# A change to a kernel

A Trainium2 kernel in raw Bass. Each change is traced through the code before it is run; then its result is given, and at the end why.

## The inputs

From the reference program:

~~~python
kernel_name = 'mk_adaln_d1_jaxref_r8_900f2b'
~~~

The reference program's inputs, by name, type and shape:

~~~text
L0_attn_x: float32 [8, 512, 128]
L0_attn_W_in: float32 [384, 128]
L0_attn_W_zxbcdt: float32 [772, 128]
L0_attn_conv_w: float32 [512, 4]
L0_attn_conv_b: float32 [512]
L0_attn_dt_bias: float32 [4]
L0_attn_A_log: float32 [4]
L0_attn_D_param: float32 [4]
L0_attn_norm_pre_w: float32 [128]
L0_attn_norm_gated_w: float32 [256]
L0_attn_W_out: float32 [128, 256]
L0_ffn_w_router: float32 [128, 8]
L0_ffn_w1: float32 [8, 128, 512]
L0_ffn_b1: float32 [8, 512]
L0_ffn_w2: float32 [8, 512, 128]
L0_ffn_b2: float32 [8, 128]
L0_c: float32 [8, 128]
L0_wmod: float32 [128, 768]
~~~

## The kernel

This version passes the check below. Parts that the changes do not touch are left out, as marked.

~~~python
import numpy as np
import concourse.bass as bass
from concourse import mybir
from contextlib import ExitStack
P = 128
F32 = mybir.dt.float32
ALU = mybir.AluOpType
ACT = mybir.ActivationFunctionType
AX = mybir.AxisListType.X
EPS = 1e-5
BIG = 1.0e30
WHOLE = 12582912.0
TOPK = 2
I32, U32 = mybir.dt.int32, mybir.dt.uint32
def wait(eng, sem, value):
    if isinstance(value, int) and value <= 0:
        return
    eng.wait_ge(sem, value)
def slots(eng, n, lag, body):
    for s in range(lag):
        body(s)
    with eng.Fori(lag, n) as s:
        body(s)
    for s in range(n, n + lag):
        body(s)
def few_slots(n, ahead, lag, body):
    for s in range(-ahead, n + lag):
        body(s, s % 2)
def inside(i, n):
    return not isinstance(i, int) or 0 <= i < n
def build(nc, x, W_in, W_z, conv_w, conv_b, dt_bias, A_log, D_param, norm_pre_w, norm_gated_w, W_out,
          w_router, w1, b1, w2, b2, c_in, wmod, consts, out):
    NB, T, D = x.shape
    NC = T // P
    NT = NB * NC
    NX = norm_gated_w.shape[0] // P
    DI = NX * P
    NH = A_log.shape[0]
    HD = DI // NH
    NBLK = NX + 2
    KC = conv_w.shape[1]
    NE, _, HID = w1.shape
    NK = HID // P
    XB0, DT0 = DI, DI + NBLK * P
    assert D == P and T == 512
    NTOK = NB * T
    RING = 8
    TILES = TOPK * NT + NE - 1
    C = layout(NB, NC, NE, TILES)
    h2_d = nc.dram_tensor("second_layernorm_rows", [NTOK, P], F32, kind="Internal").ap()
    res_d = nc.dram_tensor("expert_results", [TOPK * NTOK + TILES * P, P], F32, kind="Internal").ap()
    acs_d = nc.dram_tensor("summed_decay_rows", [NT * NH, P], F32, kind="Internal").ap()
    mod_d = nc.dram_tensor("modulation_rows", [2, NB, P], F32, kind="Internal").ap()
    with ExitStack() as ctx:
        def sb(name, shape, dt=F32):
            return ctx.enter_context(nc.sbuf_tensor(name, shape, dt))
        def pb(name, shape, dt=F32):
            return ctx.enter_context(nc.psum_tensor(name, shape, dt))
        def sem(name):
            return ctx.enter_context(nc.semaphore(name))
        x_sb = sb("x_sb", [P, NB, NC, P])
        hold = sb("hold", [P, 2 * NB * T])
        qT = hold[:, 0:NB * T].rearrange("p (b t) -> p b t", b=NB)
        hT = hold[:, NB * T:2 * NB * T].rearrange("p (b t) -> p b t", b=NB)
        res = hold[:, 0:2 * NB * T].rearrange("p (b k c d) -> p b k c d", k=TOPK, c=NC, d=P)
        w1_sb = sb("w1_sb", [P, NE, HID])
# ... lines 67 to 73 left out
        NR = NE * NK + NBLK + NX + 1 + NB
# ... lines 75 to 115 left out
        t1, t2, sq, rb = (big[:, i, :] for i in range(4, 8))
        hq = sb("hq", [P, 2, 2, T])
        xbcT = sb("xbcT", [P, 2, NBLK, T])
        wz_nat = xbcT[:, 0, 0:2, :].rearrange("p k (a d) -> p (k a) d", d=P)[:, 0:NX + NBLK, :]
        wmod_sb = xbcT[:, 1, 0:2, :].rearrange("p k t -> p (k t)")[:, 0:6 * P]
        acc = [big[:, j, :] for j in range(4)]
        cth = [sb("cth_a", [P, T])[:, :], sb("cth_b", [P, T])[:, :]]
        acsB = [big[:, 4, :], big[:, 5, :]]
        E4 = [big[:, 6, :], big[:, 7, :]]
        M4 = [sb("M4a", [P, NH * P]), sb("M4b", [P, NH * P])]
        xB = sb("xB", [P, NC, DI + P])
        Gm = sb("Gm", [P, P])
        xdt = sb("xdt", [P, 2, DI])
        xdec = sb("xdec", [P, 2, DI])
        xD = sb("xD", [P, 2, DI])
        zth = sb("zth", [P, 2, DI])
        zs = sb("zs", [P, 2, DI])
        yo = sb("yo", [P, DI])
        yd = sb("yd", [P, DI])
        ys = sb("ys", [P, DI])
        yz = sb("yz", [P, 2, DI])
        junk = sb("junk", [P, DI])
        ynT = sb("ynT", [P, 2, DI])
        gbd = hq[:, 0, :, :].rearrange("p a (b d) -> p (a b) d", d=P)
        wout_nat = zs[:, 0, :]
        dtT = zth[0:NB * NH, :, :].rearrange("p i d -> p (i d)")
        dts = xB[:, 0:2, :].rearrange("p c d -> p (c d)").rearrange("p (i n) -> p i n", i=6)
        state = sb("state", [P, 2, DI])
# ... lines 144 to 148 left out
        h2T = M4
        shB, scB = (xbcT[:, 0, 2 * i:2 * i + 2, :].rearrange("p k (a d) -> p (k a) d", d=P) for i in range(2))
        NP = 2 * NC
        NA = NT * NE
        def routed(i):
            return hold[:, i * NA:(i + 1) * NA].rearrange("p (a e) -> p a e", e=NE)
# ... lines 155 to 173 left out
        E_ = cth[0][:, 0:TILES]
        tb, tsel = (cth[1][:, i * TILES:(i + 1) * TILES] for i in range(2))
        tbT = cth[1][0:TILES, 2 * TILES:2 * TILES + P]
        t_exp = sb("t_exp", [1, TILES], I32)
        src_ix = sb("src_ix", [P, TILES], U32)
# ... lines 179 to 182 left out
        gT = big[:, 6:8, :]
        xtT = yz[:, 0, :].rearrange("p (i d) -> p i d", i=2)
        b1c = sb("b1c", [P, 4, NK])
        b2c = M4[0][:, :].rearrange("p (i d) -> p i d", i=4)
        yt = M4[1][:, :].rearrange("p (i d) -> p i d", i=4)
        bank = [pb(f"bank{i}", [P, 512]) for i in range(8)]
# ... lines 189 to 191 left out
        s_one, s_pre, s_prd, s_pra = sem("memsets_done"), sem("prep_pe"), sem("prep_dve"), sem("prep_act")
        s_gd, s_gm, s_ge = sem("gate_diag"), sem("gate_mm"), sem("gate_evac")
        s_ag = sem("stats_combined")
        s_st, s_stc, s_rs, s_rl2 = sem("stats_part"), sem("stats_done"), sem("rstd_ready"), sem("rstf_step")
        a_xh, a_T, a_ev, a_q, a_qr = sem("a_normalised"), sem("a_transposed"), sem("a_modulated"), sem("a_q"), sem("a_q_rot")
        a_t1, a_t2, a_rp, a_sq, a_n = sem("a_t1"), sem("a_t2"), sem("a_roped"), sem("a_squared"), sem("a_meansq")
        a_ln, a_ex, a_h = sem("a_ln"), sem("a_rms"), sem("a_h")
        a_d, a_de, a_dT, a_dc = sem("a_dt"), sem("a_dt_evac"), sem("a_dt_T"), sem("a_dt_done")
        s_da, s_dv, s_dp = sem("dt_act"), sem("dt_dve"), sem("dt_pe")
        s_hq = [sem("hq_even"), sem("hq_odd")]
        b_cv, b_acc, b_tap, b_tp, b_cth, b_cs = (sem("b_conv_proj"), sem("b_conv_first"), sem("b_conv_tap"),
                                                 sem("b_conv_sum"), sem("b_conv_tanh"), sem("b_conv_out"))
        b_T, b_Te, b_E, b_z, b_th, b_zs = (sem("b_T"), sem("b_T_evac"), sem("b_E"),
                                                      sem("b_z"), sem("b_z_tanh"), sem("b_zs"))
        b_St = sem("b_St")
        b_GS, b_Gm, b_M, b_xdt, b_xdec, b_xD = (sem("b_GS"), sem("b_Gm"), sem("b_M"), sem("b_xdt"), sem("b_xdec"), sem("b_xD"))
        b_sd, b_S, b_Y, b_yo, b_yd, b_ys, b_yz, b_ss = (sem("b_sdec"), sem("b_state"), sem("b_Y"), sem("b_yo"), sem("b_yd"),
                                                        sem("b_ysum"), sem("b_yz"), sem("b_ss"))
        b_rg, b_yT, b_yTe, b_O, b_xo, b_x2 = (sem("b_rg"), sem("b_yT"), sem("b_yT_evac"), sem("b_out"), sem("b_xo"),
                                             sem("b_x2"))
        s_acs, s_acT, s_acE, s_acD = sem("decay_sums"), sem("decay_sums_turned"), sem("decay_rows"), sem("decay_rows_stored")
# ... lines 213 to 235 left out
        LAG_Y, LAG_T, LAG_O = 2, 3, 4
        CONV0, CONV1, CONV_T, CONV2 = -7, -6, -5, -4
        def at(b, par, c, lag):
            db, cc = (c - lag) // NC, (c - lag) % NC
            b2 = b + db
            if not inside(b2, NB):
                return None
            return NC * b2 + cc, b2, (par + db) % 2, cc
        EARLY = NBLK
        def late(i):
            return None if i is None or (isinstance(i[0], int) and i[0] < EARLY) else i
        def run_b(slot, drain):
            def batch(b, par):
                for c in range(NC):
                    slot(b, par, c)
# ... lines 251 to 260 left out
        def phase_b(eng, slot, drain):
            for batch in run_b(slot, drain):
                with eng.Fori(1, NB // 2 - 1) as j:
                    batch(2 * j, 0)
                    batch(2 * j + 1, 1)
        def tiles(eng, stage):
            for u in range(-RING, RING):
                stage(u, u % RING)
            rounds = TILES // RING - 1
            with eng.Fori(1, rounds) as j:
                for u in range(RING):
                    stage(RING * j + u, u)
            for t in range(RING * rounds, TILES + RING):
                stage(t, t % RING)
        def tile(t, u, lag):
            return (t - lag, (u - lag) % RING) if inside(t - lag, TILES) else None
        def nth(t, u, ring):
            return t // ring if isinstance(t, int) else (t - u) * (RING // ring) // RING + u // ring
        def by_head(ap):
            return ap.rearrange("p (h q) -> p h q", h=NH)
        def per_head(ap, n):
            return ap.unsqueeze(2).broadcast_to([P, NH, n])
        def tokens(ap, b):
            return ap[:, bass.ds(b, 1), :].rearrange("p b t -> p (b t)")
        def chunk(ap, k):
            return ap[:, :, :, :].rearrange("p b c d -> p (b c) d")[:, bass.ds(k, 1), :].rearrange("p a d -> p (a d)")
        @block.sync
        def _(sp):
            for dst, src in ((cst[:, 0:3 * P], consts[:, 0:3 * P]), (rows[R_B1:R_CB, :], b1.rearrange("e (k p) -> (e k) p", p=P)),
                             (rows[R_CB:R_NG, :], conv_b.rearrange("(k p) -> k p", p=P)),
                             (rows[R_NG:R_NP, :], norm_gated_w.rearrange("(k p) -> k p", p=P)),
                             (rows[R_NP:R_C, :], norm_pre_w.rearrange("(k p) -> k p", p=P)),
                             (rows[R_C:NR, :], c_in)):
                sp.dma_start(dst, src).then_inc(s_cst, 16)
            for b in range(NB):
                sp.dma_start(x_sb[:, b, :, :], x[b, :, :].rearrange("(c p) d -> p c d", p=P)).then_inc(s_x[b], 16)
            sp.dma_start(cst[:, 3 * P:], consts[:, 3 * P:]).then_inc(s_cst2, 16)
            sp.wait_ge(s_x[NB - 1], 16)
            sp.dma_start(w1_sb[:, :, :], w1.rearrange("e d h -> d e h")).then_inc(s_moe, 16)
            sp.dma_start(w2_sb[:, :, :, :], w2.rearrange("e (k p) d -> p e k d", p=P)).then_inc(s_moe, 16)
            sp.dma_start(b2B[:, :, :], b2.rearrange("(a e) d -> a e d", a=1).broadcast_to([P, NE, P])).then_inc(s_moe, 16)
            sp.wait_ge(s_one, 1)
            sp.dma_start(wrz[:, NB * NE:(NB + 1) * NE], w_router).then_inc(s_moe, 16)
            sp.wait_ge(a_h, NB)
            sp.wait_ge(s_ge, NB)
            def fetch(b, par):
                wait(sp, b_z, NC * (b - 1))
                wait(sp, b_O, NC * (b - 1))
                for i, src in enumerate((hT, qT)):
                    sp.dma_start(hq[:, par, i, :], tokens(src, b)).then_inc(s_hq[par], 16)
            def spread(k, par):
                wait(sp, b_gap, k - 1)
                sp.dma_start(acsB[par], acs_d[bass.ds(NH * k, NH), :].rearrange("(a h) l -> a (h l)", a=1).broadcast_to([P, NH * P])
                             ).then_inc(b_row[par], 16)
            def batch_rows(b):
                for c in range(2, NC + 2):
                    spread(NC * b + c, c % 2)
            for par in range(2):
                fetch(par, par)
            sp.wait_ge(s_acE, 1)
            sp.dma_start(acs_d, acsT[:, :]).then_inc(s_acD, 16)
            sp.wait_ge(s_acD, 16)
            for par in range(2):
                spread(par, par)
            batch_rows(0)
            batch_rows(1)
            with sp.Fori(1, NB // 2 - 1) as j:
                for par in range(2):
                    fetch(2 * j + par, par)
                    batch_rows(2 * j + par)
            fetch(NB - 2, 0)
            batch_rows(NB - 2)
            fetch(NB - 1, 1)
            for c in range(2, NC):
                spread(NC * (NB - 1) + c, c % 2)
            sp.wait_ge(s_md, 16)
            sp.wait_ge(b_Y, NC * (NB - 1))
            for i, dst in enumerate((shB, scB)):
                sp.dma_start(dst, mod_d[i:i + 1, :, :].broadcast_to([P, NB, P])).then_inc(s_mb, 16)
            for g in range(NB // 2):
                sp.wait_ge(c_xm, 2 * g + 2)
                sp.dma_start(h2_d[g * NP * P:(g + 1) * NP * P, :].rearrange("(b p c) d -> p b (c d)", b=2, c=NC),
                             xm[g % 2].rearrange("p (b n) -> p b n", b=2)).then_inc(c_h2[g], 16)
# ... lines 344 to 355 left out
        def _(act):
            act.preload_act_table_set("natural_log_exp_and_others")
            for dst, src in ((win[:, :], W_in[0:P, :]),
                             (wmod_sb[:, :], wmod), (small[:, 0:NH], dt_bias.rearrange("(a h) -> a h", a=1)),
                             (small[:, NH:2 * NH], A_log.rearrange("(a h) -> a h", a=1)),
# ... lines 361 to 363 left out
                             (cw[:, :, :], conv_w.rearrange("(k p) t -> p k t", p=P))):
                act.dma_start(dst, src).then_inc(s_wts, 16)
            act.wait_ge(s_prd, 1)
            nc.scalar.activation(siluc[:, 0, :], cols[:, R_C:NR], ACT.Exp, scale=-1.0).then_inc(s_pra, 1)
# ... lines 368 to 376 left out
            def conv_first(n, j):
                act.wait_ge(b_cv, n + 1)
                wait(act, b_cs, n - 3)
                nc.scalar.activation(acc[j], bank[j % 2][:, :], ACT.Identity, scale=cwh[:, j, KC - 1:KC],
                                     bias=cbh[:, j:j + 1]).then_inc(b_acc, 1)
            def gates(b):
                act.wait_ge(s_gm, b + 1)
                o = bank[g_bank[b % 2]]
                for k in range(NX):
                    nc.scalar.activation(woB[:, b, k, :], o[:, k * P:(k + 1) * P], ACT.Copy,
                                         scale=cols[:, R_NG + k:R_NG + k + 1])
                nc.scalar.activation(gbB[:, b, :], o[:, NX * P:(NX + 1) * P], ACT.Copy).then_inc(s_ge, 1)
            def phase_a(s, par):
                if inside(s - 2, NB):
                    act.wait_ge(a_rp, s - 1)
                    wait(act, a_n, s - 2)
                    nc.scalar.activation(sq, tokens(qT, s - 2), ACT.Square).then_inc(a_sq, 1)
                if inside(s - 3, NB):
                    act.wait_ge(a_n, s - 2)
# ... lines 396 to 419 left out
            def slot(b, par, c):
                if i := at(b, par, c, LAG_Y):
                    k, _, _, cc = i
                    act.wait_ge(b_Y, k + 1)
                    wait(act, b_ys, k)
                    for h in range(NH):
                        head = slice(h * HD, (h + 1) * HD)
                        if cc:
                            ins = nc.scalar.activation(yo[:, head], bank[7][:, DI + h * HD:DI + (h + 1) * HD], ACT.Copy,
                                                       scale=dec[:, 1, bass.ds(NH * k + h, 1)])
                        elif h == 0:
                            ins = nc.scalar.activation(yo[:, :], xB[:, 0, 0:DI], ACT.Copy, scale=0.0)
                    ins.then_inc(b_yo, 1)
                if i := at(b, par, c, 0):
                    k, _, _, cc = i
                    act.wait_ge(b_T, k + 1)
                    wait(act, b_xD, k - 3)
                    wait(act, b_St, k - 3)
                    nc.scalar.activation(xB[:, cc, :], bank[2][:, 0:DI + P], ACT.Copy).then_inc(b_Te, 1)
                if i := at(b, par, c, LAG_T):
                    k, _, _, cc = i
                    act.wait_ge(b_yT, k + 1)
                    wait(act, b_O, k - 1)
                    nc.scalar.activation(ynT[:, cc % 2, :], bank[6][:, 0:DI], ACT.Copy).then_inc(b_yTe, 1)
                    wait(act, b_ms, k - 1)
                    nc.scalar.activation(junk[:, :], yz[:, cc % 2, :], ACT.Square, scale=float(DI) ** -0.5,
                                         accum_out=ss[:, cc % 2, :]).then_inc(b_ss, 1)
                if i := at(b, par, c, 0):
                    k, kb, _, cc = i
                    act.wait_ge(b_row[cc % 2], 16 * (2 * kb + cc // 2 + 1))
                    wait(act, b_M, k - 1)
                    for h in range(NH):
                        ins = nc.scalar.activation(E4[cc % 2][:, h * P:(h + 1) * P], acsB[cc % 2][:, h * P:(h + 1) * P], ACT.Abs,
                                                   bias=nacs[:, bass.ds(NH * k + h, 1)])
                    ins.then_inc(b_gap, 1)
                    act.wait_ge(b_z, k + 1)
                    wait(act, b_zs, k - 1)
                    nc.scalar.activation(zth[:, cc % 2, :], bank[4][:, 0:DI], ACT.Tanh).then_inc(b_th, 1)
                    act.wait_ge(b_gap, k + 1)
                    nc.scalar.activation(E4[cc % 2], E4[cc % 2], ACT.Exp, scale=-1.0).then_inc(b_E, 1)
                if i := at(b, par, c, CONV_T):
                    n, _, _, j = i
                    act.wait_ge(b_tp, n + 1)
                    wait(act, b_cs, n - 1)
                    nc.scalar.activation(cth[j % 2], acc[j], ACT.Tanh).then_inc(b_cth, 1)
                if i := late(at(b, par, c, CONV0)):
                    conv_first(i[0], i[3])
            act.wait_ge(s_dv, 4)
            def second_rstd(n, part):
                act.wait_ge(s_stc, n)
                nc.scalar.activation(lnv[:, part], mv[:, 1, part], ACT.Ln, bias=eps[:, 0:1]).then_inc(s_rl2, 1)
                act.wait_ge(s_rl2, n)
                nc.scalar.activation(rstd[:, part], lnv[:, part], ACT.Exp, scale=-0.5).then_inc(s_rs, 1)
            def columns(g):
                for i in range(2):
                    act.wait_ge(c_T, 2 * g + i + 1)
                    wait(act, c_lg, 2 * g + i - 1)
                    nc.scalar.activation(h2T[i][:, :], bank[i][:, :], ACT.Copy).then_inc(c_ev, 1)
            def drain(i):
                if i == 0:
                    act.preload_act_table_set("natural_log_exp_and_others")
                if i == 1:
                    second_rstd(2, slice(0, NT - NP))
# ... lines 483 to 507 left out
            for b in range(NB):
# ... lines 509 to 512 left out
                ins.then_inc(f_w, 1)
        @block.gpsimd
        def _(pool):
            nc.gpsimd.memset(ones[:, :], 1.0)
            nc.gpsimd.memset(nhalf[:, :], -0.5)
            nc.gpsimd.memset(wdtz[:, :], 0.0)
            nc.gpsimd.memset(wrz[:, 0:NB * NE], 0.0)
            nc.gpsimd.memset(wrz[:, (NB + 1) * NE:], 0.0)
            for e in range(NE):
                nc.gpsimd.memset(desc[:, e:e + 1], float(NE - e))
            nc.gpsimd.memset(eps[:, :], EPS).then_inc(s_one, 1)
            pool.wait_ge(s_prd, 13)
            for dst, g in ((gad, 2), (gbd, 5)):
                ins = nc.gpsimd.tensor_tensor(dst[:, :, :], ident.unsqueeze(1).broadcast_to([P, NB, P]),
                                              mod[:, g, :].unsqueeze(2).broadcast_to([P, NB, P]), ALU.mult)
            ins.then_inc(s_gd, 1)
            def phase_a(s, par):
                if inside(s - 3, NB):
                    pool.wait_ge(a_ex, s - 2)
                    nc.gpsimd.tensor_tensor(tokens(hT, s - 3), tokens(qT, s - 3), rb, ALU.mult).then_inc(a_h, 1)
                if inside(s - 1, NB):
                    pool.wait_ge(a_t2, s)
                    nc.gpsimd.tensor_tensor(tokens(qT, s - 1), t1, t2, ALU.add).then_inc(a_rp, 1)
            few_slots(NB, 1, 4, phase_a)
            pool.wait_ge(s_dv, 6)
            pool.wait_ge(s_prd, 3)
            def slot(b, par, c):
                if i := at(b, par, c, LAG_Y):
                    k, kb, _, cc = i
                    if cc in (1, 2):
                        pool.wait_ge(b_S, (NC - 1) * kb + cc)
                        nc.gpsimd.tensor_tensor(by_head(sdec[:, :]), by_head(state[:, (cc + 1) % 2, :]),
                                                per_head(dec[:, 2, bass.ds(NH * k, NH)], HD), ALU.mult).then_inc(b_sd, 1)
                if i := at(b, par, c, 1):
                    k, kb, _, cc = i
                    xv = by_head(xB[:, cc, 0:DI])
                    pool.wait_ge(b_Te, k + 1)
                    wait(pool, b_Y, k - 1)
                    nc.gpsimd.tensor_tensor(by_head(xdt[:, cc % 2, :]), xv,
                                            per_head(dt_[:, bass.ds(k, 1), :].rearrange("p a h -> p (a h)"), HD),
                                            ALU.mult).then_inc(b_xdt, 1)
                    if cc != NC - 1:
                        wait(pool, b_St, k - 1)
                        nc.gpsimd.tensor_tensor(by_head(xdec[:, cc % 2, :]), xv,
                                                per_head(dtdec[:, bass.ds(k, 1), :].rearrange("p a h -> p (a h)"), HD),
                                                ALU.mult).then_inc(b_xdec, 1)
                    wait(pool, b_yd, k - 1)
                    nc.gpsimd.tensor_tensor(by_head(xD[:, cc % 2, :]), xv, per_head(hb[:, 2 * NH:3 * NH], HD), ALU.mult
                                            ).then_inc(b_xD, 1)
                if i := at(b, par, c, 1):
                    k, _, _, cc = i
                    q = cc % 2
                    pool.wait_ge(b_E, k + 1)
                    pool.wait_ge(b_Gm, k + 1)
                    wait(pool, b_Y, k - 1)
                    nc.gpsimd.tensor_tensor(by_head(M4[q][:, :]), by_head(E4[q]),
                                            Gm[:, :].unsqueeze(1).broadcast_to([P, NH, P]), ALU.mult).then_inc(b_M, 1)
                if i := at(b, par, c, LAG_T):
                    k, _, _, cc = i
                    q = cc % 2
                    pool.wait_ge(b_ss, k + 1)
                    wait(pool, b_rg, k - 1)
                    nc.gpsimd.tensor_tensor(ms[:, q, :], ss[:, q, :], eps[:, :], ALU.add).then_inc(b_ms, 1)
                    pool.wait_ge(b_ms, k + 1)
                    wait(pool, b_xo, k - 1)
                    nc.gpsimd.tensor_tensor(rg[:, q, :], ms[:, q, :], nhalf[:, :], ALU.pow).then_inc(b_rg, 1)
                if i := at(b, par, c, LAG_Y):
                    k, _, _, cc = i
                    pool.wait_ge(b_yd, k + 1)
                    wait(pool, b_yz, k)
                    nc.gpsimd.tensor_tensor(ys[:, :], yo[:, :], yd[:, :], ALU.add).then_inc(b_ys, 1)
            def scale(g):
                for i in range(2):
                    pool.wait_ge(c_xh, 2 * g + i + 1)
                    x3 = xh2[g % 2][:, i * T:(i + 1) * T].rearrange("p (c d) -> p c d", d=P)
                    nc.gpsimd.tensor_tensor(x3, x3, scB[:, 2 * g + i:2 * g + i + 1, :].broadcast_to([P, NC, P]), ALU.mult
                                            ).then_inc(c_sx, 1)
            def drain(i):
                if i == 2:
                    pool.wait_ge(s_mb, 32)
                if i in (2, 3):
                    scale(i - 2)
            phase_b(pool, slot, drain)
            scale(NB // 2 - 2)
            scale(NB // 2 - 1)
            pool.wait_ge(s_cst2, 16)
            for g in range(TOPK * NT // 8):
                half = slice(8 * (g % 2), 8 * (g % 2) + 8)
                pool.wait_ge(t_tile, g + 1)
                nc.gpsimd.tensor_tensor(istile[:, half, :], istile[:, half, :],
                                        cst[:, C["ids"]][:, 8 * g:8 * g + 8].unsqueeze(2).broadcast_to([P, 8, TILES]), ALU.mult
                                        ).then_inc(t_num, 1)
            for g in range(NB // 2):
                pool.wait_ge(c_h2[g], 16)
            pool.wait_ge(t_src, 1)
            AHEAD = 4
            for t in range(TILES + AHEAD):
                if t < TILES:
                    wait(pool, e_T, t - RING + 1)
                    nc.gpsimd.indirect_dma_start(xt[:, t % RING, :], None, h2_d,
                                                 bass.IndirectOffsetOnAxis(src_ix[:, t:t + 1], 0)).then_inc(e_ld[t % RING], 16)
                if t >= AHEAD:
                    n = t - AHEAD
                    pool.wait_ge(e_y, n + 1)
                    nc.gpsimd.indirect_dma_start(res_d, bass.IndirectOffsetOnAxis(dst_ix[:, n:n + 1], 0), yt[:, n % 4, :], None
                                                 ).then_inc(e_sc[n % 4], 16)
            for b in range(NB):
                pool.wait_ge(f_sum, b + 1)
                nc.gpsimd.tensor_tensor(res[:, b, 1, :, :], res[:, b, 0, :, :], gbB[:, b:b + 1, :].broadcast_to([P, NC, P]),
                                        ALU.mult).then_inc(f_gb, 1)
        @block.vector
        def _(dve):
            X_FIRST = NB // 2 + 1
            dve.wait_ge(s_pre, 1)
            nc.vector.tensor_copy(cols[:, :], bank[0][:, 0:NR]).then_inc(s_prd, 1)
            def stats(b):
                for c in range(NC):
                    ins = nc.vector.bn_stats(st6[:, bass.ds(NC * b + c, 1), :].rearrange("p a m -> p (a m)"),
                                             x_sb[:, bass.ds(b, 1), c, :].rearrange("p b d -> p (b d)"))
                ins.then_inc(s_st, 1)
# ... lines 633 to 700 left out
            def normalise(b, xh):
                for c in range(NC):
                    ins = nc.vector.tensor_scalar(xh[:, c * P:(c + 1) * P],
                                                  x_sb[:, bass.ds(b, 1), c, :].rearrange("p b d -> p (b d)"),
                                                  mv[:, 0, bass.ds(NC * b + c, 1)],
                                                  rstd[:, bass.ds(NC * b + c, 1)], ALU.subtract, ALU.mult)
                return ins
            dve.wait_ge(s_rs, 1)
            def conv_taps(n, j):
                dve.wait_ge(b_acc, n + 1)
                for t in range(1, KC):
                    ins = nc.vector.scalar_tensor_tensor(out=acc[j][:, t:T], in0=bank[j % 2][:, 0:T - t],
                                                         scalar=cwh[:, j, KC - 1 - t:KC - t], in1=acc[j][:, t:T],
                                                         op0=ALU.mult, op1=ALU.add)
                    if t < KC - 1:
                        ins.then_inc(b_tap, 1)
                        dve.wait_ge(b_tap, (KC - 2) * n + t)
                ins.then_inc(b_tp, 1)
            dve.wait_ge(s_cst2, 16)
            def phase_a(s, par):
                if inside(s + 1, NB):
                    wait(dve, a_T, s)
                    normalise(s + 1, xh[:, 1 - par, :]).then_inc(a_xh, 1)
                if inside(s - 1, NB):
                    dve.wait_ge(a_q, s)
                    wait(dve, a_rp, s - 1)
                    nc.vector.tensor_tensor(t1, bank[1][:, :], ropeC, ALU.mult).then_inc(a_t1, 1)
                    dve.wait_ge(a_qr, s)
                    nc.vector.tensor_tensor(t2, bank[2][:, :], ropeS, ALU.mult).then_inc(a_t2, 1)
                if inside(s - NB - 1, EARLY):
                    conv_taps(s - NB - 1, s - NB - 1)
# ... lines 732 to 745 left out
            def link(ins):
                chain[0] += 1
                ins.then_inc(s_link, 1)
                dve.wait_ge(s_link, chain[0])
# ... lines 750 to 770 left out
            dve.wait_ge(s_dv, 6)
            def tap(i, t):
                n, _, _, j = i
                if t == 1:
                    dve.wait_ge(b_acc, n + 1)
                else:
                    dve.wait_ge(b_tap, (KC - 2) * n + t - 1)
                nc.vector.scalar_tensor_tensor(out=acc[j][:, t:T], in0=bank[j % 2][:, 0:T - t],
                                               scalar=cwh[:, j, KC - 1 - t:KC - t], in1=acc[j][:, t:T],
                                               op0=ALU.mult, op1=ALU.add).then_inc(b_tap if t < KC - 1 else b_tp, 1)
            def slot(b, par, c):
                conv = late(at(b, par, c, CONV1))
                if i := at(b, par, c, CONV2):
                    n, bw, wpar, j = i
                    dve.wait_ge(b_cth, n + 1)
                    wait(dve, b_T if j < NX else b_GS, NC * (bw - 1))
                    if j == NX + 1:
                        wait(dve, b_Y, NC * (bw - 1))
                    nc.vector.scalar_tensor_tensor(out=xbcT[:, wpar, j, :], in0=cth[j % 2], scalar=1.0, in1=acc[j],
                                                   op0=ALU.add, op1=ALU.mult).then_inc(b_cs, 1)
                if i := at(b, par, c, 1):
                    k, _, _, cc = i
                    dve.wait_ge(b_GS, k + 1)
                    wait(dve, b_M, k)
                    nc.vector.tensor_tensor(Gm[:, :], bank[5][:, 0:P], triI, ALU.mult).then_inc(b_Gm, 1)
                if conv:
                    tap(conv, 1)
                if i := at(b, par, c, 1):
                    k, _, _, cc = i
                    q = cc % 2
                    dve.wait_ge(b_th, k + 1)
                    wait(dve, b_yz, k - 1)
                    nc.vector.scalar_tensor_tensor(out=zs[:, q, :], in0=zth[:, q, :], scalar=1.0, in1=bank[4][:, 0:DI],
                                                   op0=ALU.add, op1=ALU.mult).then_inc(b_zs, 1)
                if i := at(b, par, c, LAG_Y):
                    k, kb, _, cc = i
                    dve.wait_ge(b_Y, k + 1)
                    wait(dve, b_ys, k)
                    dve.wait_ge(b_xD, k + 1)
                    dve.wait_ge(b_yo, k + 1)
                    nc.vector.tensor_tensor(yd[:, :], bank[7][:, 0:DI], xD[:, cc % 2, :], ALU.add).then_inc(b_yd, 1)
                if conv:
                    tap(conv, 2)
                if i := at(b, par, c, LAG_Y):
                    k, kb, _, cc = i
                    if cc != NC - 1:
                        dve.wait_ge(b_St, k + 1)
                    if cc == 0:
                        nc.vector.tensor_copy(state[:, 0, :], bank[5][:, P:P + DI]).then_inc(b_S, 1)
                    elif cc != NC - 1:
                        dve.wait_ge(b_sd, (NC - 2) * kb + cc)
                        nc.vector.tensor_tensor(state[:, cc % 2, :], sdec[:, :], bank[5][:, P:P + DI], ALU.add).then_inc(b_S, 1)
                if conv:
                    tap(conv, 3)
                if i := at(b, par, c, LAG_Y):
                    k, _, _, cc = i
                    q = cc % 2
                    dve.wait_ge(b_ys, k + 1)
                    wait(dve, b_yT, k - 1)
                    wait(dve, b_ss, k - 1)
                    nc.vector.tensor_tensor(yz[:, q, :], ys[:, :], zs[:, q, :], ALU.mult).then_inc(b_yz, 1)
                if i := at(b, par, c, LAG_O):
                    k, _, _, cc = i
                    dve.wait_ge(b_O, k + 1)
                    dve.wait_ge(b_rg, k + 1)
                    nc.vector.scalar_tensor_tensor(out=xo[:, :], in0=bank[6][:, 2 * P:3 * P], scalar=rg[:, cc % 2, 0:1],
                                                   in1=chunk(x_sb, k), op0=ALU.mult, op1=ALU.add).then_inc(b_xo, 1)
                if i := at(b, par, c, LAG_O + 1):
                    k, _, _, cc = i
                    dve.wait_ge(b_x2, k + 1)
# ... lines 841 to 846 left out
            def norm(g):
                wait(dve, c_xm, 2 * g - 2)
                for i in range(2):
                    normalise(2 * g + i, xh2[g % 2][:, i * T:(i + 1) * T]).then_inc(c_xh, 1)
            def shift(g):
                for i in range(2):
                    b, part = 2 * g + i, slice(i * T, (i + 1) * T)
                    dve.wait_ge(c_sx, b + 1)
                    wait(dve, c_T, b - 3)
                    if g > 1:
                        dve.wait_ge(c_h2[g - 2], 16)
                    nc.vector.tensor_tensor(xm[g % 2][:, part].rearrange("p (c d) -> p c d", d=P),
                                            xh2[g % 2][:, part].rearrange("p (c d) -> p c d", d=P),
                                            shB[:, b:b + 1, :].broadcast_to([P, NC, P]), ALU.add).then_inc(c_xm, 1)
            def drain(i):
                if i == 0:
                    mean_var(2, slice(0, NT - NP), NB + NT - NP)
                if i == 2:
                    dve.wait_ge(s_rs, 2)
                    norm(0)
                if i == 3:
                    norm(1)
                    dve.wait_ge(s_mb, 32)
                    shift(0)
# ... lines 871 to 879 left out
            def link(ins):
                nlink[0] += 1
                ins.then_inc(c_link, 1)
                dve.wait_ge(c_link, nlink[0])
            def bc(a):
                return a.unsqueeze(2).broadcast_to([P, a.shape[1], NE])
            def per_expert(a, n):
                return a.unsqueeze(1).broadcast_to([P, n, NE])
            def first_of(src, i):
                link(nc.vector.tensor_reduce(top[:, i, :], src, AX, ALU.max))
                link(nc.vector.tensor_tensor(eq, src, bc(top[:, i, :]), ALU.is_equal))
                link(nc.vector.tensor_tensor(eq, eq, per_expert(desc[:, :], NT), ALU.mult))
                link(nc.vector.tensor_reduce(pick[:, :], eq, AX, ALU.max))
                link(nc.vector.tensor_tensor(oh[:, i, :, :], eq, bc(pick[:, :]), ALU.is_equal))
# ... lines 894 to 997 left out
        def _(pe):
# ... lines 999 to 1015 left out
            def conv_proj(n, b, j):
                wait(pe, b_tp, n - 1)
                nc.tensor.matmul(bank[j % 2][:, :], wzT[:, XB0 + j * P:XB0 + (j + 1) * P], tokens(hT, b),
                                 start=True, stop=True).then_inc(b_cv, 1)
            def gates(b):
                if b == 0:
                    pe.wait_ge(s_gd, 1)
                wait(pe, s_ge, b - 1)
                o = bank[g_bank[b % 2]]
                for k in range(NX):
                    nc.tensor.matmul(o[:, k * P:(k + 1) * P], wout_nat[:, k * P:(k + 1) * P], gad[:, b, :], start=True, stop=True)
                nc.tensor.matmul(o[:, NX * P:(NX + 1) * P], ones[:, :], gbd[:, b, :], start=True, stop=True).then_inc(s_gm, 1)
            def phase_a(s, par):
# ... lines 1029 to 1044 left out
                if inside(s - 4, NB):
                    pe.wait_ge(a_h, s - 3)
                    nc.tensor.matmul(bank[4][0:NB * NH, :], wdtz[:, (NB - s + 4) * NH:(2 * NB - s + 4) * NH],
                                     tokens(hT, s - 4), start=(s == 4), stop=(s == NB + 3)).then_inc(a_d, 1)
                if inside(s - 1, NB):
                    gates(s - 1)
# ... lines 1051 to 1062 left out
            dA = dtA[:, :, :].rearrange("p a h -> p (a h)")
            for i, m in enumerate((triS, triI, ones[:, :])):
                mm = nc.tensor.matmul(bank[5][:, i * NT * NH:(i + 1) * NT * NH], m, dA, start=True, stop=True)
            mm.then_inc(s_dp, 1)
            pe.wait_ge(s_acs, 1)
            nc.tensor.transpose(bank[4][:, 0:P], acs[:, :], ident).then_inc(s_acT, 1)
            def slot(b, par, c):
                if i := at(b, par, c, LAG_Y):
                    k, kb, kpar, cc = i
                    q = cc % 2
                    pe.wait_ge(b_M, k + 1)
                    pe.wait_ge(b_xdt, k + 1)
                    wait(pe, b_yd, k)
                    for h in range(NH):
                        mm = nc.tensor.matmul(bank[7][:, h * HD:(h + 1) * HD], M4[q][:, h * P:(h + 1) * P],
                                              xdt[:, q, h * HD:(h + 1) * HD], start=True, stop=True)
                    if cc:
                        pe.wait_ge(b_S, (NC - 1) * kb + cc)
                        mm = nc.tensor.matmul(bank[7][:, DI:2 * DI], xbcT[:, kpar, NX + 1, cc * P:(cc + 1) * P],
                                              state[:, (cc + 1) % 2, :], start=True, stop=True)
                    mm.then_inc(b_Y, 1)
                    wait(pe, b_Gm, k + 1)
                    wait(pe, b_S, (NC - 1) * kb + cc)
                    if cc != NC - 1:
                        pe.wait_ge(b_xdec, (NC - 1) * kb + cc + 1)
                        mm = nc.tensor.matmul(bank[5][:, P:P + DI], xB[:, cc, DI:DI + P], xdec[:, q, :], start=True, stop=True)
                        mm.then_inc(b_St, 1)
                    else:
                        pe.sem_inc(b_St, 1)
                if i := at(b, par, c, 1):
                    k, kb, kpar, cc = i
                    wait(pe, b_Gm, k)
                    tok = slice(cc * P, (cc + 1) * P)
                    nc.tensor.matmul(bank[5][:, 0:P], xbcT[:, kpar, NX, tok], xbcT[:, kpar, NX + 1, tok],
                                     start=True, stop=True).then_inc(b_GS, 1)
                if i := at(b, par, c, 0):
                    k, kb, kpar, cc = i
                    tok = slice(cc * P, (cc + 1) * P)
                    if cc == 0:
                        pe.wait_ge(b_cs, NBLK * (kb + 1))
                    wait(pe, b_Te, k)
                    for i in range(NX + 1):
                        mm = nc.tensor.transpose(bank[2][:, i * P:(i + 1) * P], xbcT[:, kpar, i, tok], ident)
                    mm.then_inc(b_T, 1)
                if i := at(b, par, c, LAG_T):
                    k, _, _, cc = i
                    pe.wait_ge(b_yz, k + 1)
                    wait(pe, b_x2, k - 1)
                    for i in range(NX):
                        mm = nc.tensor.transpose(bank[6][:, i * P:(i + 1) * P], yz[:, cc % 2, i * P:(i + 1) * P], ident)
                    mm.then_inc(b_yT, 1)
                if i := at(b, par, c, 0):
                    k, kb, kpar, cc = i
                    tok = slice(cc * P, (cc + 1) * P)
                    if cc == 0:
                        pe.wait_ge(s_hq[kpar], 16 * kb + 32 - 16 * kpar)
                    wait(pe, b_zs, k)
                    nc.tensor.matmul(bank[4][:, 0:DI], hq[:, kpar, 0, tok], wzT[:, 0:DI], start=True, stop=True).then_inc(b_z, 1)
                if i := late(at(b, par, c, CONV0)):
                    conv_proj(i[0], i[1], i[3])
                if i := at(b, par, c, LAG_O):
                    k, kb, kpar, cc = i
                    nxt = at(b, par, c, LAG_T)
                    pe.wait_ge(b_yTe, k + 2 if nxt else k + 1)
                    if not nxt:
                        wait(pe, b_x2, k)
                    for i in range(NX):
                        nc.tensor.matmul(bank[6][:, 2 * P:3 * P], ynT[:, cc % 2, i * P:(i + 1) * P],
                                         woB[:, bass.ds(kb, 1), i, :].rearrange("p b d -> p (b d)"),
                                         start=(i == 0), stop=(i == NX - 1))
                    nc.tensor.matmul(bank[6][:, 3 * P:4 * P], hq[:, kpar, 1, cc * P:(cc + 1) * P], tokens(gad, kb),
                                     start=True, stop=True).then_inc(b_O, 1)
            def turn(g):
                for i in range(2):
# ... lines 1137 to 1194 left out
INPUTS = ["x", "W_in", "W_z", "conv_w", "conv_b", "dt_bias", "A_log", "D_param", "norm_pre_w", "norm_gated_w", "W_out",
          "w_router", "w1", "b1", "w2", "b2", "c_in", "wmod"]
NAMES = {"x": "L0_attn_x", "W_in": "L0_attn_W_in", "W_z": "L0_attn_W_zxbcdt", "conv_w": "L0_attn_conv_w",
# ... lines 1198 to 1201 left out
def layout(NB, NC, NE, TILES):
    T, parts, at = NC * P, {}, 3 * P
    for name, n in (("cos", T), ("sin", T), ("ids", TOPK * NB * NC), ("lane", P), ("tile", TILES), ("nobody", TILES),
                    ("steps", NB * NC), ("upto", NE * NE)):
        parts[name] = slice(at, at + n)
        at += n
    parts["all"] = slice(0, at)
    return parts
def constants(NB, T, NE):
    NTOK, NT, NC = NB * T, NB * T // P, T // P
    TILES = TOPK * NT + NE - 1
# ... lines 1213 to 1215 left out
    cos = np.tile(np.cos(ang), (P // 4, 1))
    sin = np.tile(np.concatenate([-np.sin(ang), np.sin(ang)]), (P // 8, 1))
    e = np.arange(NE)
    def rows(a):
        return np.broadcast_to(a, (P, a.shape[-1]))
# ... lines 1221 to 1228 left out
def kernel(**inputs):
    import concourse.bacc as bacc
    from concourse.bass_utils import run_bass_kernel_spmd
    nc = bacc.Bacc("TRN2", target_bir_lowering=False, num_devices=1)
    arrays = {n: np.ascontiguousarray(inputs[NAMES[n]]) for n in INPUTS}
    arrays["consts"] = constants(*arrays["x"].shape[:2], arrays["w1"].shape[0])
    args = {n: nc.dram_tensor(n, a.shape, mybir.dt.from_np(a.dtype), kind="ExternalInput").ap() for n, a in arrays.items()}
    out = nc.dram_tensor("out", arrays["x"].shape, F32, kind="ExternalOutput").ap()
    build(nc, out=out, **args)
    r = run_bass_kernel_spmd(nc, [arrays], core_ids=[0])
    return r.results[0]["out"]
~~~

## The check

Each version is built for the chip and then run in the instruction-level simulator with its race detector on. The run must end, and the outputs must be finite and agree with the reference within bounds. A version can fail by a data race, a semaphore race, a deadlock, NaN or inf, wrong values, a read of memory that it has not written, or a refusal by the build. The simulator fills memory that was never written with NaN and refuses most reads of bytes that still belong to an earlier tile.

## Change 1, to the kernel above

~~~diff
--- before.py
+++ after.py
@@ -131,7 +131,6 @@
         zth = sb("zth", [P, 2, DI])
         zs = sb("zs", [P, 2, DI])
         yo = sb("yo", [P, DI])
-        yd = sb("yd", [P, DI])
         ys = sb("ys", [P, DI])
         yz = sb("yz", [P, 2, DI])
         junk = sb("junk", [P, DI])
@@ -198,7 +197,7 @@
         a_ln, a_ex, a_h = sem("a_ln"), sem("a_rms"), sem("a_h")
         a_d, a_de, a_dT, a_dc = sem("a_dt"), sem("a_dt_evac"), sem("a_dt_T"), sem("a_dt_done")
         s_da, s_dv, s_dp = sem("dt_act"), sem("dt_dve"), sem("dt_pe")
-        s_hq = [sem("hq_even"), sem("hq_odd")]
+        s_hq, s_q = [sem("h_even"), sem("h_odd")], [sem("q_even"), sem("q_odd")]
         b_cv, b_acc, b_tap, b_tp, b_cth, b_cs = (sem("b_conv_proj"), sem("b_conv_first"), sem("b_conv_tap"),
                                                  sem("b_conv_sum"), sem("b_conv_tanh"), sem("b_conv_out"))
         b_T, b_Te, b_E, b_z, b_th, b_zs = (sem("b_T"), sem("b_T_evac"), sem("b_E"),
@@ -303,35 +302,34 @@
             sp.dma_start(wrz[:, NB * NE:(NB + 1) * NE], w_router).then_inc(s_moe, 16)
             sp.wait_ge(a_h, NB)
             sp.wait_ge(s_ge, NB)
-            def fetch(b, par):
-                wait(sp, b_z, NC * (b - 1))
-                wait(sp, b_O, NC * (b - 1))
-                for i, src in enumerate((hT, qT)):
-                    sp.dma_start(hq[:, par, i, :], tokens(src, b)).then_inc(s_hq[par], 16)
+            def fetch(b, par, i):
+                wait(sp, b_O if i else b_z, NC * (b - 1))
+                sp.dma_start(hq[:, par, i, :], tokens((hT, qT)[i], b)).then_inc((s_q if i else s_hq)[par], 16)
             def spread(k, par):
                 wait(sp, b_gap, k - 1)
                 sp.dma_start(acsB[par], acs_d[bass.ds(NH * k, NH), :].rearrange("(a h) l -> a (h l)", a=1).broadcast_to([P, NH * P])
                              ).then_inc(b_row[par], 16)
-            def batch_rows(b):
-                for c in range(2, NC + 2):
-                    spread(NC * b + c, c % 2)
             for par in range(2):
-                fetch(par, par)
+                for i in range(2):
+                    fetch(par, par, i)
             sp.wait_ge(s_acE, 1)
             sp.dma_start(acs_d, acsT[:, :]).then_inc(s_acD, 16)
             sp.wait_ge(s_acD, 16)
-            for par in range(2):
-                spread(par, par)
-            batch_rows(0)
-            batch_rows(1)
+            def ahead(b, par):
+                spread(NC * b + 0, 0)
+                fetch(b + 1, 1 - par, 0)
+                spread(NC * b + 1, 1)
+                spread(NC * b + 2, 0)
+                spread(NC * b + 3, 1)
+                fetch(b + 1, 1 - par, 1)
+            for c in range(NC):
+                spread(c, c % 2)
+            ahead(1, 1)
             with sp.Fori(1, NB // 2 - 1) as j:
                 for par in range(2):
-                    fetch(2 * j + par, par)
-                    batch_rows(2 * j + par)
-            fetch(NB - 2, 0)
-            batch_rows(NB - 2)
-            fetch(NB - 1, 1)
-            for c in range(2, NC):
+                    ahead(2 * j + par, par)
+            ahead(NB - 2, 0)
+            for c in range(NC):
                 spread(NC * (NB - 1) + c, c % 2)
             sp.wait_ge(s_md, 16)
             sp.wait_ge(b_Y, NC * (NB - 1))
@@ -460,8 +458,8 @@
                 if i := at(b, par, c, CONV_T):
                     n, _, _, j = i
                     act.wait_ge(b_tp, n + 1)
-                    wait(act, b_cs, n - 1)
-                    nc.scalar.activation(cth[j % 2], acc[j], ACT.Tanh).then_inc(b_cth, 1)
+                    wait(act, b_cs, n)
+                    nc.scalar.activation(bank[3][:, :], acc[j], ACT.Tanh).then_inc(b_cth, 1)
                 if i := late(at(b, par, c, CONV0)):
                     conv_first(i[0], i[3])
             act.wait_ge(s_dv, 4)
@@ -556,7 +554,7 @@
                         nc.gpsimd.tensor_tensor(by_head(xdec[:, cc % 2, :]), xv,
                                                 per_head(dtdec[:, bass.ds(k, 1), :].rearrange("p a h -> p (a h)"), HD),
                                                 ALU.mult).then_inc(b_xdec, 1)
-                    wait(pool, b_yd, k - 1)
+                    wait(pool, b_ys, k - 1)
                     nc.gpsimd.tensor_tensor(by_head(xD[:, cc % 2, :]), xv, per_head(hb[:, 2 * NH:3 * NH], HD), ALU.mult
                                             ).then_inc(b_xD, 1)
                 if i := at(b, par, c, 1):
@@ -578,9 +576,10 @@
                     nc.gpsimd.tensor_tensor(rg[:, q, :], ms[:, q, :], nhalf[:, :], ALU.pow).then_inc(b_rg, 1)
                 if i := at(b, par, c, LAG_Y):
                     k, _, _, cc = i
-                    pool.wait_ge(b_yd, k + 1)
-                    wait(pool, b_yz, k)
-                    nc.gpsimd.tensor_tensor(ys[:, :], yo[:, :], yd[:, :], ALU.add).then_inc(b_ys, 1)
+                    pool.wait_ge(b_yo, k + 1)
+                    pool.wait_ge(b_xD, k + 1)
+                    wait(pool, b_yd, k)
+                    nc.gpsimd.tensor_tensor(ys[:, :], yo[:, :], xD[:, cc % 2, :], ALU.add).then_inc(b_ys, 1)
             def scale(g):
                 for i in range(2):
                     pool.wait_ge(c_xh, 2 * g + i + 1)
@@ -786,15 +785,17 @@
                     wait(dve, b_T if j < NX else b_GS, NC * (bw - 1))
                     if j == NX + 1:
                         wait(dve, b_Y, NC * (bw - 1))
-                    nc.vector.scalar_tensor_tensor(out=xbcT[:, wpar, j, :], in0=cth[j % 2], scalar=1.0, in1=acc[j],
+                    nc.vector.scalar_tensor_tensor(out=xbcT[:, wpar, j, :], in0=bank[3][:, :], scalar=1.0, in1=acc[j],
                                                    op0=ALU.add, op1=ALU.mult).then_inc(b_cs, 1)
+                if conv:
+                    tap(conv, 1)
                 if i := at(b, par, c, 1):
                     k, _, _, cc = i
                     dve.wait_ge(b_GS, k + 1)
                     wait(dve, b_M, k)
                     nc.vector.tensor_tensor(Gm[:, :], bank[5][:, 0:P], triI, ALU.mult).then_inc(b_Gm, 1)
                 if conv:
-                    tap(conv, 1)
+                    tap(conv, 2)
                 if i := at(b, par, c, 1):
                     k, _, _, cc = i
                     q = cc % 2
@@ -802,15 +803,13 @@
                     wait(dve, b_yz, k - 1)
                     nc.vector.scalar_tensor_tensor(out=zs[:, q, :], in0=zth[:, q, :], scalar=1.0, in1=bank[4][:, 0:DI],
                                                    op0=ALU.add, op1=ALU.mult).then_inc(b_zs, 1)
+                if conv:
+                    tap(conv, 3)
                 if i := at(b, par, c, LAG_Y):
                     k, kb, _, cc = i
                     dve.wait_ge(b_Y, k + 1)
-                    wait(dve, b_ys, k)
-                    dve.wait_ge(b_xD, k + 1)
-                    dve.wait_ge(b_yo, k + 1)
-                    nc.vector.tensor_tensor(yd[:, :], bank[7][:, 0:DI], xD[:, cc % 2, :], ALU.add).then_inc(b_yd, 1)
-                if conv:
-                    tap(conv, 2)
+                    dve.wait_ge(b_ys, k + 1)
+                    nc.vector.tensor_tensor(bank[7][:, 0:DI], bank[7][:, 0:DI], ys[:, :], ALU.add).then_inc(b_yd, 1)
                 if i := at(b, par, c, LAG_Y):
                     k, kb, _, cc = i
                     if cc != NC - 1:
@@ -820,15 +819,13 @@
                     elif cc != NC - 1:
                         dve.wait_ge(b_sd, (NC - 2) * kb + cc)
                         nc.vector.tensor_tensor(state[:, cc % 2, :], sdec[:, :], bank[5][:, P:P + DI], ALU.add).then_inc(b_S, 1)
-                if conv:
-                    tap(conv, 3)
                 if i := at(b, par, c, LAG_Y):
                     k, _, _, cc = i
                     q = cc % 2
-                    dve.wait_ge(b_ys, k + 1)
+                    dve.wait_ge(b_yd, k + 1)
                     wait(dve, b_yT, k - 1)
                     wait(dve, b_ss, k - 1)
-                    nc.vector.tensor_tensor(yz[:, q, :], ys[:, :], zs[:, q, :], ALU.mult).then_inc(b_yz, 1)
+                    nc.vector.tensor_tensor(yz[:, q, :], bank[7][:, 0:DI], zs[:, q, :], ALU.mult).then_inc(b_yz, 1)
                 if i := at(b, par, c, LAG_O):
                     k, _, _, cc = i
                     dve.wait_ge(b_O, k + 1)
@@ -1072,7 +1069,7 @@
                     q = cc % 2
                     pe.wait_ge(b_M, k + 1)
                     pe.wait_ge(b_xdt, k + 1)
-                    wait(pe, b_yd, k)
+                    wait(pe, b_yz, k)
                     for h in range(NH):
                         mm = nc.tensor.matmul(bank[7][:, h * HD:(h + 1) * HD], M4[q][:, h * P:(h + 1) * P],
                                               xdt[:, q, h * HD:(h + 1) * HD], start=True, stop=True)
@@ -1115,7 +1112,7 @@
                     k, kb, kpar, cc = i
                     tok = slice(cc * P, (cc + 1) * P)
                     if cc == 0:
-                        pe.wait_ge(s_hq[kpar], 16 * kb + 32 - 16 * kpar)
+                        pe.wait_ge(s_hq[kpar], 8 * kb + 16 - 8 * kpar)
                     wait(pe, b_zs, k)
                     nc.tensor.matmul(bank[4][:, 0:DI], hq[:, kpar, 0, tok], wzT[:, 0:DI], start=True, stop=True).then_inc(b_z, 1)
                 if i := late(at(b, par, c, CONV0)):
@@ -1124,6 +1121,8 @@
                     k, kb, kpar, cc = i
                     nxt = at(b, par, c, LAG_T)
                     pe.wait_ge(b_yTe, k + 2 if nxt else k + 1)
+                    if cc == 0:
+                        pe.wait_ge(s_q[kpar], 8 * kb + 16 - 8 * kpar)
                     if not nxt:
                         wait(pe, b_x2, k)
                     for i in range(NX):
~~~

### Trace

1. The diff, in order.
   - `yd` is deleted from SBUF.
   - `s_hq` keeps two semaphores, and a new pair `s_q` is added.
   - Sync queue: `fetch` moves one half (`i`=0 is h, `i`=1 is q) with its own wait and semaphore. `batch_rows` becomes `ahead`, which interleaves spreads with the fetch of batch b+1.
   - ScalarE: conv tanh writes `bank[3]` instead of `cth[j % 2]`, waiting for `b_cs` n instead of n-1.
   - GpSimd: xD waits on `b_ys` instead of `b_yd`. `ys` becomes yo + xD, with waits on `b_yo`, `b_xD` and `b_yd` k.
   - VectorE: conv output reads `bank[3]`, and the three taps move earlier. The yd step adds `ys` into `bank[7][:, 0:DI]` in place, and `yz` reads bank 7 and waits on `b_yd`.
   - TensorE: bank 7 is reused after `b_yz` k. The `s_hq` thresholds change, and there is a new `s_q` wait before the out projection.

2. Semaphore thresholds. Each batch now gives 16 to `s_hq[par]` and 16 to `s_q[par]`, where it used to give 32 to one. The wait is `8 * kb + 16 - 8 * kpar`. For kb=0, par 0: 16. For kb=1: 8+16-8=16. For kb=2: 32. For kb=3: 32. The need is 16*(kb//2+1), giving 16, 16, 32, 32. Inside the loop at LAG_O=4=NC, b=2j gives kb=2j-1 and kpar=1, so the wait is 16j, and batch 2j-1 is the j-th odd one. The counts agree.

3. Can two DMAs share one of these semaphores in flight? The h fetch of kb+2 waits for `b_z` >= NC*(kb+1), and those projections come after TensorE's wait for batch kb. The q fetch of kb+2 waits for `b_O` >= NC*(kb+1), again after the matching `s_q` wait. Each wait is passed before the next increment can start, so only full increments satisfy it.

4. Overwrites of `hq`. `hq[:, par, 0]` is read by the z matmul only, and `hq[:, par, 1]` by the last matmul of LAG_O only. `fetch(b+1, 1-par, 0)` overwrites batch b-1 after `b_z` >= NC*b, which covers items up to NC*b-1. The q half uses the same number on `b_O`. `gbd` lies over `hq[:, 0]`, and `sp.wait_ge(s_ge, NB)` still precedes the first fetch.

5. Coverage of the sync loop. Spreads 0..3 come first, then `ahead(1,1)` gives 4..7 and h and q of batch 2. The loop j=1..NB/2-2 gives batches 2..NB-3 and fetches 3..NB-2. `ahead(NB-2,0)` fetches NB-1 into parity 1, and the final four spreads close. Every k is spread once, with parity k%2, behind `b_gap` >= k-1.

6. Does the queue block itself? In `ahead(b)` the h fetch stands before spread 4b+1 and waits for z item 4b-1, done in TensorE slot 4b-1. That needs ScalarE work only through slot 4b-1, whose rows are already issued. The q fetch waits for `b_O` 4b, item 4b-1, done in slot 4b+3. It needs `b_yTe` for item 4b, which ScalarE does in slot 4b+3 before its row wait, and spread 4b+3 stands before this fetch anyway. Spread 4b+4 is needed only in ScalarE slot 4b+4. Batch b+1's q is needed in slot 4(b+1)+4, so no cycle forms.

7. Bank 3 as a single buffer. ScalarE in slot s handles n=s+5 and waits for `b_cs` >= s+5, so item s+4 must be consumed. VectorE consumes item s+4 first in slot s, waiting for `b_cth` s+5 from ScalarE slot s-1. First trips: tanh 0 in slot -5 has no wait, tanh 1 in slot -4 waits for output 0, made in slot -4. The alternation is strict, so ScalarE and VectorE never share the bank at once. The Trainium skill treats such sharing as a collision even at different addresses, so this matters.

8. Does another user touch bank 3 in the phase? Printed phase B matmuls use 0, 1, 2, 4, 5, 6 and 7; `columns` uses 0 and 1. Gates banks are evacuated by ScalarE itself before its slots. The remaining phase A users and `turn` are partly left out and are not guessed. ScalarE may write fp32 PSUM, and the conv output takes one PSUM and one SBUF tensor, which is legal. The `E_` and `tb` aliases of `cth` belong to the later router; their writers are left out.

9. New sum. `ys` k needs yo (`b_yo` k+1), xD (`b_xD` k+1) and the previous reader of `ys` (`b_yd` k, now the in-place add). ScalarE overwrites `yo` after `b_ys` k, the only reader. xD k overwrites the slot of k-2 after `b_ys` >= k-1, which covers item k-2. All three lifetimes close.

10. Removed VectorE waits: `b_ys` k, `b_xD` k+1, `b_yo` k+1. The add now waits for `b_ys` k+1, and GpSimd raised it only after both `b_yo` and `b_xD`. ScalarE's read of `bank[7][:, DI:]` is therefore finished before VectorE touches bank 7, which rules out a bank conflict in item k. The next item's ScalarE read follows `b_Y`, whose matmuls waited for `b_yz`, so it cannot meet VectorE's `yz` read.

11. In-place data. `bank[7][:, 0:DI]` has identical input and output patterns, fp32, with `ys` in SBUF. `yz` reads it after `b_yd` k+1, which supplies the same-engine semaphore the Trainium skill demands. TensorE replaces bank 7 with `start=True` after `b_yz` k, so written-bits from the vector write play no part. The arithmetic is (Y + (yo+xD))*zs, the same sum in another order.

12. Could the serial chain deadlock? In slot s VectorE's add for item s-2 needs GpSimd's `ys`. Before that GpSimd does M of s-1, needing `b_Gm` s (VectorE, earlier in the slot) and `b_E` s (ScalarE slot s-1). It then does rg of s-3, needing `b_ss` from ScalarE slot s, behind `b_T` and `b_yT` of TensorE slot s. TensorE needs `b_yz` from slot s-1 for bank 7, and `b_yz` s-2 for item s-3, also slot s-1. Its z matmul needs zs s-1, which stands before the add. No arrow returns to the add.

13. Moved taps. Tap 1 in slot s takes n=s+6 and needs `b_acc` s+7, from `conv_first` at the end of ScalarE slot s-1. That needs `b_cv` from TensorE slot s-1, after z, which needs zs of item s-2 in VectorE slot s-1. Nothing waits on this slot's Gm. Taps 2 and 3 keep their `b_tap` waits (2n+1, 2n+2), and `b_tp` rises earlier. Bank 5 keeps Gm before state on VectorE, so the GS write still precedes the state read.

14. End of the phase. The last q fetch is covered by `s_q` at batch NB-1, then `b_O`, then the VectorE residual, ahead of reuse of `hold`. SBUF shrinks by `yd`, and two semaphores are added; the total is not printable, but the growth is small.

15. Forecast: no fault is found. The riskiest new access is the in-place vector write of bank 7, beside ScalarE's read of its other half. `pool.wait_ge(b_yo, k + 1)` together with `dve.wait_ge(b_ys, k + 1)` closes it. Residual doubt lies in left-out users of bank 3 and in the prologue of `run_b`.

Verdict before the run: it passes the check (chance of passing: 87 in 100).

### Result

The version passed the check. It also gave the right result on a Trainium2 chip.

## Why change 1 passed

A near version failed with a data race:

~~~text
PsumBankConflict: PSUM bank conflict (core 0): DVE WRITE(bank4) and the earlier PE WRITE(bank4) both use PSUM bank 4, partitions 0-31, and nothing orders them: the earlier instruction is PE instruction #141 and engine DVE is only synchronized with PE instructions through #137.
Prior Instruction I-6322 :  PE Matmult wait:S[b_zs]>=2 out=[dt.float32@bank4_set:[[512, 128], [1, 256]]] in=[dt.float32@wzT_set:[[768, 128], [1, 256]], dt.float32@hq_set+256:[[2048, 128], [1, 128]]] start_tensor_calc=True stop_tensor_calc=True tile_size=(128, 128) tile_position=(0, 0)  update:S[b_z]++1
[cut]
~~~

From that version to this one (the hunks that bear on the fault; 3 others are left out):

~~~diff
--- before.py
+++ after.py
@@ -803,10 +805,10 @@
                                                    op0=ALU.add, op1=ALU.mult).then_inc(b_zs, 1)
                 if conv:
-                    tap(conv, 2)
+                    tap(conv, 3)
                 if i := at(b, par, c, LAG_Y):
                     k, kb, _, cc = i
                     dve.wait_ge(b_Y, k + 1)
                     dve.wait_ge(b_ys, k + 1)
-                    nc.vector.tensor_tensor(bank[4][:, DI:2 * DI], bank[7][:, 0:DI], ys[:, :], ALU.add).then_inc(b_yd, 1)
+                    nc.vector.tensor_tensor(bank[7][:, 0:DI], bank[7][:, 0:DI], ys[:, :], ALU.add).then_inc(b_yd, 1)
                 if i := at(b, par, c, LAG_Y):
                     k, kb, _, cc = i
@@ -826,5 +826,5 @@
                     wait(dve, b_yT, k - 1)
                     wait(dve, b_ss, k - 1)
-                    nc.vector.tensor_tensor(yz[:, q, :], bank[4][:, DI:2 * DI], zs[:, q, :], ALU.mult).then_inc(b_yz, 1)
+                    nc.vector.tensor_tensor(yz[:, q, :], bank[7][:, 0:DI], zs[:, q, :], ALU.mult).then_inc(b_yz, 1)
                 if i := at(b, par, c, LAG_O):
                     k, _, _, cc = i
@@ -1070,5 +1070,5 @@
                     pe.wait_ge(b_M, k + 1)
                     pe.wait_ge(b_xdt, k + 1)
-                    wait(pe, b_yd, k)
+                    wait(pe, b_yz, k)
                     for h in range(NH):
                         mm = nc.tensor.matmul(bank[7][:, h * HD:(h + 1) * HD], M4[q][:, h * P:(h + 1) * P],
~~~

The risk was where VectorE puts the sum that replaces `yd`. It writes `bank[7][:, 0:DI]` in place and reads it again for `yz`, so TensorE must stay out of bank 7 until that read ends. `wait(pe, b_yz, k)` ahead of the `bank[7]` matmuls does this; in the other direction stands `dve.wait_ge(b_Y, k + 1)`. ScalarE's read of the bank's upper half is finished through `b_yo`, then `b_ys`, before the add.

The near version wrote the sum to `bank[4][:, DI:2 * DI]`. The message names PE #141, the z matmul with `S[b_zs]>=2` and `hq_set+256`: item 2, in slot 2. In that slot VectorE makes `zs` for item 1, which raises `b_zs` to 2 and frees that matmul, and then does the sum for item 0. The DVE write is likely that sum. VectorE had waited only for PE work up to #137, and the z matmul waits for no `b_yd` or `b_yz`. The columns are disjoint (0 to 255 against the upper half), but the message faults the shared bank and partitions 0-31. The Trainium skill states the same rule: two engines on one bank and quadrant collide whatever the address.

The move to bank 7 is what cures this; the taps' new places are not needed for it.

The trace in hindsight. The forecast was right. Steps 10 and 11 decided it: `b_yo`, then `b_ys`, keeps ScalarE off bank 7, and `b_yz` keeps TensorE off.

Step 7, "tanh 0 in slot -5 has no wait", is false: its `b_cs` wait is at 0 and drops out, but `act.wait_ge(b_tp, n + 1)` still asks for 1. Step 13, "Nothing waits on this slot's Gm", holds only for what tap 1 needs; as worded it is false: GpSimd has `pool.wait_ge(b_Gm, k + 1)`, and TensorE waits on `b_Gm` too, for this item in the next slot. Neither slip changes the finding.

Step 8 rested on left-out lines for bank 3's other users, as did step 7's first trips (`run_b`). The pass found no conflict there in the checked run. The chip run gave the right result.

To carry over. When an intermediate moves from SBUF into PSUM, list every engine that touches the chosen bank, at any columns, and check that each is ordered against both the new write and its last read.
